# Image and text cross-attention followed by a top-two mixture of experts

A Trainium2 kernel in raw Bass, and a series of changes to it. Each change is traced through the code, then its result is given.

The kernel runs a loop over batch items in which attention, layer norm, gating and token routing of neighbouring items overlap, each engine following its own instruction stream and waiting on named semaphores. Routed rows are scattered into `slots_d`, one region per expert, and filler rows carry the out-of-range token index `far`. A second phase walks blocks of 256 rows: `sp` loads `xs`, the expert's eight weight pieces into four `raw` slots and the bias `b3s`; `act` and `dve` split each piece into high and low parts; `pe` multiplies; `pool` gathers and scatters the output rows. The number of blocks, `used`, and the tables `ebi` and `rowi` are computed on chip by `dve`. All order between engines and DMAs comes from semaphore counts such as `raw_in`, `el_done`, `share_set` and `added`.

## The inputs

The reference program's inputs, by name, type and shape:

~~~text
x: float32 [8, 112, 512]
ctx_2048: float32 [8, 375, 512]
L0_xattn_q_w: float32 [512, 512]
L0_xattn_q_b: float32 [512]
L0_xattn_k_w: float32 [512, 512]
L0_xattn_k_b: float32 [512]
L0_xattn_v_w: float32 [512, 512]
L0_xattn_v_b: float32 [512]
L0_xattn_k_img_w: float32 [512, 512]
L0_xattn_k_img_b: float32 [512]
L0_xattn_v_img_w: float32 [512, 512]
L0_xattn_v_img_b: float32 [512]
L0_xattn_o_w: float32 [512, 512]
L0_xattn_o_b: float32 [512]
L0_xattn_norm_q_w: float32 [512]
L0_xattn_norm_k_w: float32 [512]
L0_xattn_norm_k_img_w: float32 [512]
L0_ffn_W1: float32 [8, 512, 1024]
L0_ffn_b1: float32 [8, 1024]
L0_ffn_W2: float32 [8, 1024, 1024]
L0_ffn_b2: float32 [8, 1024]
L0_ffn_W3: float32 [8, 1024, 512]
L0_ffn_b3: float32 [8, 512]
L0_ffn_Wg: float32 [512, 8]
L0_ffn_bg: float32 [8]
~~~

## The kernel

This version passes the check below. Parts that the changes do not touch are left out, as marked.

~~~python
from contextlib import ExitStack
import concourse.bass as bass
from concourse import mybir
F32 = mybir.dt.float32
F32R = mybir.dt.float32r
U32 = mybir.dt.uint32
I32 = mybir.dt.int32
ALU = mybir.AluOpType
ACT = mybir.ActivationFunctionType
AX = mybir.AxisListType
P = 128
B, L, D = 8, 112, 512
NC = D // P
NH, HD = 16, 32
IMG, KEYS = 257, 375
TXT = KEYS - IMG
IMGE = IMG + 1
KT = 3
TAIL = KEYS - 2 * P
KP = KEYS + 1
TOK = L + KEYS
E, H = 8, 1024
T = B * L
BLOCK = 256
MAX_BLOCKS = (2 * T - E) // BLOCK + E
REGION = 9 * P
ROW = 528
FAR = 4096
PIECE = 2048
PIECES = 8
LN_EPS, RMS_EPS = 1e-5, 1e-6
WQ, WKI, WK, WVI, WV, WO = range(6)
V_QB, V_KB, V_KIB, V_VB, V_VIB, V_NQ, V_NK, V_NKI = range(8)
BIG = ("k0", "k1", "kt", "o", "qt", "k2", "k3", "v0", "v1", "v2")
FILL = {0: [("k0", 0, 4)], 1: [("k1", 0, 4)], 2: [("kt", 0, 2)], 3: [("kt", 2, 4)], 4: [("o", 0, 2), ("kx", 0, 1)],
# ... lines 36 to 38 left out
EVACUATE_AT = {1: ["k0"], 2: ["k1"], 4: ["kt"], 5: ["xT"], 8: ["qt"], 9: ["k2"], 12: ["v0"], 13: ["rb"], 14: ["v1"]}
CHUNKS = [range(0, 4), range(4, 8)] + [range(8 + 2 * i, 10 + 2 * i) for i in range(4)]
KEYS_AT = {14: (1, 0), 0: (2, -1), 1: (3, -1)}
ORDER = (WKI, WK, WQ, WVI, WV, WO)
WEIGHTS_AT = {2: 2, 7: 3, 11: 4, 15: 5}
KEYS_HIGH_AT = {1: 1, 5: 2, 8: 3}
KEYS_LOW_AT = {2: 1, 6: 2, 10: 3}
SQUARES_AT = {1: "k0", 2: "k1", 5: "kx", 9: "k2", 10: "k3"}
LAG = 2
FIRST, LAST, DONE = 0, B - 1, B
def tile_use(name, b):
    i = BIG.index(name)
    o = BIG.index("o")
    each = len(BIG)
    if b <= FIRST:
        g = (each - 1) * (b - FIRST + 1) + i - (i > o)
    else:
        g = 2 * (each - 1) + each * (min(b, LAST) - 1) + (i if b < LAST else b - LAST)
    return g % 2, g // 2
FULL = -(-T // BLOCK)
PARTS = (slice(0, IMGE), slice(IMG, KEYS))
FILLS = BLOCK // P
def cross_attention_moe(nc, x, ctxT, ctx_last, wT, vecs, o_b, wg, bg, experts, b12, b3, out):
    with ExitStack() as ctx:
        def sb(name, shape, dt=F32):
            return ctx.enter_context(nc.sbuf_tensor(name, shape, dt))
        def psum(name, shape):
            return ctx.enter_context(nc.psum_tensor(name, shape, F32))
        def sem(name):
            return ctx.enter_context(nc.semaphore(name))
        slots_d = nc.dram_tensor("slots_d", (E * REGION, ROW), F32).ap()
        rows_out = out.rearrange("b l d -> (b l) d")
        vlast_d = nc.dram_tensor("vlast_d", (B, D), F32).ap()
# ... lines 72 to 98 left out
        def part(n):
            off[0] += n
            return scr[:, off[0] - n:off[0]]
# ... lines 102 to 155 left out
        EH = [w2[:, i * PIECE:(i + 1) * PIECE] for i in range(4)]
        EL = [w2[:, (4 + i) * PIECE:(5 + i) * PIECE] for i in range(4)]
# ... lines 158 to 169 left out
        S = {n: sem(n) for n in (
            "vec_in", "small_in", "aggr", "held", "wh_done", "wl_done", "xl_in", "xlh", "xll", "consts", "zeroed", "zero_stored",
            "vbias_done", "nq_done", "vlast_mm", "vlast_sb", "vlast_out",
            "x_in", "c_in", "ch0_done", "ch1_done", "cl_done", "xr_in", "xr_ob", "ln1_stats", "ln1_mv", "ln1_var", "ln1_rstd", "xn_done",
            "ln2_stats", "ln2_mv", "ln2_var", "ln2_rstd", "xh_done",
            "squares", "xT_mm", "kx_mm", "q_mm", "ms_mm", "rb_mm", "xT_read", "kx_read", "q_read", "ms_read", "rb_read", "sum_a", "sum_b", "r_done", "rms_done", "q_done", "k_done", "qh_done", "ql_done", "kh_done", "kl_done",
            "s_ready", "max_done", "exp_done", "inverted", "normal_img", "normal_txt", "t_ready", "pt_done",
            "pv_ready", "a_done", "ah_done", "al_done", "x1_stored",
            "xg_done", "gate_in", "lg_done", "lg_max", "xt_done", "gate_ready", "g_exp", "g_inv", "g_weights", "g_top", "g_topi", "g_index", "g_sel", "g_mask",
            "g_sofar", "rank_ready", "rank_read", "slot_sum", "slotu_done", "table", "count_ready", "fill_ready", "filled", "slots_done", "b3_in",
            "share_set", "gathered", "row_done", "added",
            "eh_done", "el_done", "y_piece", "hid_ready", "gel_done", "hh_done", "hl_done",
            "xs_in", "xT_ready", "xTh_done", "xTl_done", "y_sb")}
        tile_ready = [sem(f"tile_ready{i}") for i in range(2)]
        tile_free = [sem(f"tile_free{i}") for i in range(2)]
        wraw_in = [sem(f"wraw_in{i}") for i in range(2)]
        raw_in = [sem(f"raw_in{i}") for i in range(4)]
        scattered = [sem(f"scattered{i}") for i in range(2)]
        vrow_in = [sem(f"vrow_in{i}") for i in range(2)]
        def taken(eng, name, b):
            bank, cnt = tile_use(name, b)
            eng.wait_ge(tile_free[bank], cnt + 1)
        block = ctx.enter_context(nc.Block())
        def bodies(body):
            for b in range(-1, DONE + 1):
                body(b, b % 2)
# ... lines 196 to 203 left out
        def _(sp):
# ... lines 205 to 220 left out
            def body(b, p):
                if has_heads(b):
                    taken(sp, "v2", b - 1)
                    sp.dma_start(vn[p][0:1, 2, :], vlast_d[b:b + 1, :]).then_inc(vrow_in[p], 16)
                if has_prep(b):
                    if b < LAST - 1:
                        sp.wait_ge(S["xh_done"], b + 2)
                        sp.dma_start(xb[0:L, :], x[b + 2]).then_inc(S["x_in"], 16)
                        next_context(b)
                if fixed(b, -1):
                    sp.wait_ge(S["zeroed"], 1)
                    for e in range(E):
                        sp.dma_start(slots_d[e * REGION:e * REGION + BLOCK, :].rearrange("(p r) d -> p r d", p=P),
                                     rows[:, 1, :].unsqueeze(1).to_broadcast([P, FILLS, ROW])).then_inc(S["zero_stored"], 16)
                    sp.wait_ge(S["vlast_sb"], 1)
                    sp.dma_start(vlast_d, vlast).then_inc(S["vlast_out"], 16)
                    sp.wait_ge(S["vlast_out"], 16)
                if fixed(b, LAST):
                    sp.wait_ge(S["pv_ready"], NC * LAST)
                    sp.wait_ge(S["cl_done"], 2 * B)
                    sp.wait_ge(S["k_done"], NC * B)
                    for pc in range(3):
                        sp.dma_start(raw[pc], experts[0, pc]).then_inc(raw_in[pc], 16)
                if has_tail(b):
                    taken(sp, "o", b)
                    sp.dma_start(out[b - 1], x1[0:L, :]).then_inc(S["x1_stored"], 16)
                if has_heads(b):
                    if has_tail(b):
                        sp.wait_ge(S["gate_ready"], b)
                    sp.dma_start(xr[0:L, :], x[b]).then_inc(S["xr_in"], 16)
            bodies(body)
            sp.wait_ge(S["pv_ready"], NC * B)
            for pc in range(3, PIECES):
                if pc >= 4:
                    sp.wait_ge(S["eh_done"], pc - 3)
                    sp.wait_ge(S["el_done"], pc - 3)
                sp.dma_start(raw[pc % 4], experts[0, pc]).then_inc(raw_in[pc % 4], 16)
            sp.wait_ge(scattered[0], 32 * (B // 2))
            sp.wait_ge(scattered[1], 32 * (B // 2))
            sp.dma_start(xs, slots_d[0:BLOCK, :].rearrange("(t p) d -> p t d", p=P)).then_inc(S["xs_in"], 16)
            sp.dma_start(b3s[:, :], b3[0:1, :].rearrange("e d -> (e d)").partition_broadcast(P)).then_inc(S["b3_in"], 16)
            used = sp.value_load(ebi[0:1, MAX_BLOCKS + 1:MAX_BLOCKS + 2], min_val=1, max_val=MAX_BLOCKS)
            with sp.Fori(0, MAX_BLOCKS) as j:
                with sp.If(j < used):
                    e = sp.value_load(ebi[0:1, bass.ds(j + 1, 1)], min_val=0, max_val=E - 1)
                    row = sp.value_load(rowi[0:1, bass.ds(j + 1, 1)], min_val=0, max_val=E * REGION - BLOCK)
                    sp.wait_ge(S["filled"], 16 * FILLS * E)
                    sp.wait_ge(S["xT_ready"], j + 1)
                    sp.wait_ge(S["share_set"], 2 * j + 2)
                    sp.dma_start(xs, slots_d[bass.ds(row, BLOCK), :].rearrange("(t p) d -> p t d", p=P)).then_inc(S["xs_in"], 16)
                    for pc in range(PIECES):
                        if pc == PIECES - 1:
                            sp.wait_ge(S["y_sb"], j + 1)
                            sp.dma_start(b3s[:, :], b3[bass.ds(e, 1), :].rearrange("e d -> (e d)").partition_broadcast(P)).then_inc(S["b3_in"], 16)
                        sp.wait_ge(S["eh_done"], PIECES * j + pc + 5)
                        sp.wait_ge(S["el_done"], PIECES * j + pc + 5)
                        sp.dma_start(raw[pc % 4], experts[bass.ds(e, 1), pc].rearrange("a p n -> (a p) n")).then_inc(raw_in[pc % 4], 16)
                    sp.wait_ge(S["added"], 32 * (j + 1))
                    sp.sem_inc(S["held"], 1)
            for slot in range(3):
                sp.wait_ge(raw_in[slot], 16 * 2 * (used + 1))
                sp.sem_inc(S["held"], 1)
            for name, value in (("xs_in", 16 * (used + 1)), ("xT_ready", used + 1), ("el_done", PIECES * used + 3),
                                ("hl_done", 16 * used + 4), ("added", 32 * used)):
                sp.wait_ge(S[name], value)
                sp.sem_inc(S["held"], 1)
            sp.wait_ge(raw_in[3], 16 * 2 * (used + 1))
            sp.sem_inc(S["held"], 1)
            sp.wait_ge(S["b3_in"], 16 * (used + 1))
            sp.sem_inc(S["held"], 1)
        @block.gpsimd
        def _(pool):
            pool.iota(iota[:, :], [[1, P]], base=0, channel_multiplier=0, allow_small_or_imprecise_dtypes=True)
            pool.iota(pidx[:, :], [[1, 1]], base=0, channel_multiplier=1, allow_small_or_imprecise_dtypes=True)
            pool.memset(ones[:, :], 1.0)
            pool.memset(mhalf[:, :], -0.5)
            pool.memset(lneps[:, :], LN_EPS).then_inc(S["consts"], 1)
            pool.dma_start(obr[:, :], o_b.rearrange("(a d) -> a d", a=1).partition_broadcast(P)).then_inc(S["small_in"], 16)
            pool.dma_start(wgs[:, :, :], wg).then_inc(S["small_in"], 16)
            pool.dma_start(bgr[:, :], bg.rearrange("(a d) -> a d", a=1).partition_broadcast(P)).then_inc(S["small_in"], 16)
            pool.dma_start(b12s[:, :, :], b12).then_inc(S["small_in"], 16)
            pool.memset(rows[:, :, :], 0.0)
            pool.memset(far[:, :], float(FAR)).then_inc(S["consts"], 1)
            pool.wait_ge(S["consts"], 2)
            pool.tensor_copy(rows[:, 1, D:D + 1].bitcast(U32), far[:, :]).then_inc(S["zeroed"], 1)
            def rstd(b_count, mv, ve, rs, tag):
                pool.wait_ge(S[tag + "_mv"], b_count)
                pool.tensor_tensor(ve[0:L, :], mv[0:L, 1:2], lneps[0:L, :], ALU.add).then_inc(S[tag + "_var"], 1)
                pool.wait_ge(S[tag + "_var"], b_count)
                pool.tensor_tensor(rs[0:L, :], ve[0:L, :], mhalf[0:L, 0:1], ALU.pow).then_inc(S[tag + "_rstd"], 1)
# ... lines 311 to 333 left out
            def attended_high(b, g):
                pool.wait_ge(S["a_done"], NC * b + g + 1)
                pool.tensor_copy(a2[:, 0, g, :], af[:, :]).then_inc(S["ah_done"], 1)
            def split_ctx_high(n, i):
                pool.wait_ge(S["c_in"], 16 * (n + 1))
                taken(pool, ("v1", "v2")[i], n - 2)
                pool.tensor_copy(c_part(cH)[i], cr[:, :, PARTS[i]]).then_inc(S[("ch0_done", "ch1_done")[i]], 1)
            def add_block(j):
                e = pool.value_load(ebi[0:1, j:j + 1], min_val=0, max_val=E - 1)
                pool.wait_ge(S["xs_in"], 16 * (j + 1))
                pool.tensor_copy(tok[:, :], xs[:, :, D].bitcast(U32)).then_inc(S["share_set"], 1)
                pool.tensor_copy(share[:, :], xs[:, :, bass.ds(e + (D + 1), 1)].rearrange("p t a -> p (t a)")).then_inc(S["share_set"], 1)
                pool.wait_ge(S["share_set"], 2 * j + 2)
                for t in range(2):
                    pool.indirect_dma_start(
                        out=sofar_out[:, t, :], out_offset=None, in_=rows_out,
                        in_offset=bass.IndirectOffsetOnAxis(ap=tok[:, t:t + 1], axis=0),
                        bounds_check=T - 1, oob_is_err=False).then_inc(S["gathered"], 16)
                for t in range(2):
                    pool.wait_ge(S["row_done"], 2 * j + t + 1)
                    pool.indirect_dma_start(
                        out=rows_out, out_offset=bass.IndirectOffsetOnAxis(ap=tok[:, t:t + 1], axis=0),
                        in_=ys[:, t, :], in_offset=None, bounds_check=T - 1, oob_is_err=False).then_inc(S["added"], 16)
                pool.wait_ge(S["added"], 32 * (j + 1))
            def scatter(r):
                pool.wait_ge(S["slotu_done"], r + 1)
                for c in range(2):
                    pool.indirect_dma_start(
                        out=slots_d, out_offset=bass.IndirectOffsetOnAxis(ap=slotu[0:L, r % 2, c:c + 1], axis=0),
                        in_=rows[0:L, r % 2, :], in_offset=None).then_inc(scattered[r % 2], 16)
            def body(b, p):
                if fixed(b, -1):
                    rstd(1, mv1, ve1, rs1, "ln1")
                for h in range(NH):
                    if h == 0 and has_prep(b) and not fixed(b, -1):
                        split_ctx_high(b + 1, 1)
                    if h in KEYS_HIGH_AT and has_heads(b):
                        split_keys(b, p, KEYS_HIGH_AT[h])
                    if h == 1 and has_prep(b) and not fixed(b, -1):
                        pool.wait_ge(S["ms_read"], b + 1)
                    if h in SQUARES_AT and has_prep(b):
                        square(SQUARES_AT[h], b, p)
                    if h == 3 and has_tail(b):
                        attended_high(b - 1, 3)
                        if fixed(b, FIRST + 1):
                            pool.wait_ge(S["small_in"], 64)
                        pool.wait_ge(S["xr_in"], 16 * b)
                        pool.tensor_tensor(xr[0:L, :], xr[0:L, :], obr[0:L, :], ALU.add).then_inc(S["xr_ob"], 1)
                    if h == 4 and has_route(b):
                        if fixed(b, FIRST + 2):
                            pool.wait_ge(S["zero_stored"], 16 * E)
                        scatter(b - 2)
                    if h in (7, 11, 15) and has_heads(b):
                        attended_high(b, (h - 7) // 4)
                    if h == 7 and has_tail(b):
                        rstd(b, mv2, ve2, rs2, "ln2")
                    if h == 9 and has_prep(b):
                        square("q", b, p)
                    if h == 12 and has_prep(b):
                        pool.wait_ge(S["ms_read"], b + 2)
                        pool.tensor_tensor(rr[:, :], msb[:, :], mhalf[:, :], ALU.pow).then_inc(S["r_done"], 1)
                    if h == 13 and has_prep(b + 1):
                        rstd(b + 3, mv1, ve1, rs1, "ln1")
                    if h == 14 and has_prep(b):
                        split_queries(b + 1, 1 - p)
                        split_keys(b + 1, 1 - p, 0)
                    if h == 14 and has_prep(b + 1):
                        split_ctx_high(b + 2, 0)
            bodies(body)
            pool.wait_ge(scattered[0], 32 * (B // 2))
            pool.memset(rows[:, 0, :], 0.0).then_inc(S["zeroed"], 1)
            pool.wait_ge(S["zeroed"], 2)
            pool.tensor_copy(rows[:, 0, D:D + 1].bitcast(U32), far[:, :]).then_inc(S["zeroed"], 1)
            scatter(LAST)
            pool.wait_ge(S["zeroed"], 3)
            pool.wait_ge(S["fill_ready"], 1)
            for t in range(FILLS):
                for e in range(E):
                    pool.indirect_dma_start(
                        out=slots_d, out_offset=bass.IndirectOffsetOnAxis(ap=fillu[:, t, e:e + 1], axis=0),
                        in_=rows[:, 0, :], in_offset=None).then_inc(S["filled"], 16)
            pool.wait_ge(S["x1_stored"], 16 * B)
            pool.wait_ge(S["slots_done"], 1)
            used = pool.value_load(ebi[0:1, MAX_BLOCKS + 1:MAX_BLOCKS + 2], min_val=1, max_val=MAX_BLOCKS)
            for j in range(MAX_BLOCKS):
                if j < E:
                    add_block(j)
                else:
                    with pool.If(used > j):
                        add_block(j)
        @block.scalar
        def _(act):
            def split_weights(i):
                act.wait_ge(wraw_in[i % 2], 16 * (i // 2 + 1))
                act.activation(wH(ORDER[i]), raw_w[i % 2], ACT.Copy).then_inc(S["wh_done"], 1)
            split_weights(0)
# ... lines 430 to 435 left out
            def evacuate(name, b, p):
# ... lines 437 to 449 left out
                if name in ("v0", "v1", "v2"):
                    t = int(name[1])
                    rows = P if t < 2 else TAIL
                    act.activation(vn[1 - p][0:rows, t, :], tiles[0:rows, bank, :], ACT.Copy).then_inc(tile_free[bank], 1)
                if name in ("qt", "kt"):
                    rows = L if name == "qt" else TXT
                    act.activation(xn[0:rows, :], tiles[0:rows, bank, :], ACT.Copy).then_inc(tile_free[bank], 1)
                if name in ("k0", "k1", "k2", "k3"):
                    c = int(name[1])
# ... lines 459 to 480 left out
            def gate_exp(r):
                act.wait_ge(S["lg_max"], r + 1)
                act.activation(ex[0:L, :], lg[0:L, :], ACT.Exp, bias=lmax[0:L, :], accum_out=gsum[0:L, :]).then_inc(S["g_exp"], 1)
            def convert(use, slot):
                act.wait_ge(raw_in[slot], 16 * (use + 1))
                act.activation(EH[slot], raw[slot], ACT.Copy).then_inc(S["eh_done"], 1)
            def body(b, p):
                for h in range(NH):
                    if fixed(b, -1) and h in WEIGHTS_AT:
                        split_weights(WEIGHTS_AT[h])
                    if h == 10 and has_prep(b):
                        evacuate("k3", b, p)
                    if h % 4 and has_heads(b):
                        weigh(b, p, h)
                    if h == 0 and has_tail(b):
                        normalise(b - 1, NH - 1)
                    if h and has_heads(b):
                        normalise(b, h - 1)
                    if h < LAG:
                        if has_tail(b):
                            take_transposed(b - 1, NH - LAG + h)
                    elif has_heads(b):
                        take_transposed(b, h - LAG)
                    if h == 0 and has_heads(b):
                        evacuate("v2", b - 1, 1 - p)
                    for name in EVACUATE_AT.get(h, ()):
                        if has_prep(b):
                            evacuate(name, b, p)
                    if h == 12 and has_tail(b):
                        act.wait_ge(S["gate_in"], b)
                        act.activation(xt, pvb[:, 0:NC * L].rearrange("p (c q) -> p c q", c=NC), ACT.Copy).then_inc(S["xt_done"], 1)
                    if h % 4 == 0 and has_heads(b):
                        weigh(b, p, h)
                    if h == 0 and has_route(b):
                        gate_exp(b - 2)
                    if fixed(b, DONE) and h == 3:
                        for pc in range(3):
                            convert(0, pc)
                    if fixed(b, -1) and h == 15:
                        act.wait_ge(S["vlast_mm"], 1)
                        act.activation(vlast, pvb[0:B, :], ACT.Copy).then_inc(S["vlast_sb"], 1)
                        act.wait_ge(S["vbias_done"], 1)
            bodies(body)
            gate_exp(LAST)
            def split_input(j):
                act.wait_ge(S["xT_ready"], j + 1)
                act.activation(xTH, xTb[:, :, :].rearrange("p b (c n) -> p (b c) n", n=BLOCK), ACT.Copy).then_inc(S["xTh_done"], 1)
            act.sem_inc(S["gel_done"], 4)
            convert(0, 3)
            act.wait_ge(S["slots_done"], 1)
            split_input(0)
            act.wait_ge(S["small_in"], 64)
            used = act.value_load(ebi[0:1, MAX_BLOCKS + 1:MAX_BLOCKS + 2], min_val=1, max_val=MAX_BLOCKS)
            with act.Fori(0, MAX_BLOCKS) as j:
                with act.If(j < used):
                    e = act.value_load(ebi[0:1, bass.ds(j, 1)], min_val=0, max_val=E - 1)
                    for pc in range(PIECES):
                        if pc < 6:
                            for m in CHUNKS[pc]:
                                act.wait_ge(S["hid_ready"], 16 * j + m + 1)
                                act.wait_ge(S["hl_done"], 16 * j + m + 1)
                                act.activation(gel[:, m % 4, :], hid[m % 4][:, 0:BLOCK], ACT.Gelu,
                                               bias=b12s[:, bass.ds(e, 1), m:m + 1].rearrange("p a o -> p (a o)")
# ... lines 544 to 552 left out
        def _(dve):
# ... lines 554 to 566 left out
            def split_ctx_low(n, i):
                dve.wait_ge(S[("ch0_done", "ch1_done")[i]], n)
                dve.tensor_tensor(c_part(cL)[i], cr[:, :, PARTS[i]], c_part(cH)[i].bitcast(F32), ALU.subtract).then_inc(S["cl_done"], 1)
# ... lines 570 to 574 left out
            def ln_apply(count, dst, src, mv, rs, tag, done):
                dve.wait_ge(S[tag + "_rstd"], count)
                dve.tensor_scalar(dst, src[0:L, :], mv[0:L, 0:1], rs[0:L, 0:1], ALU.subtract, ALU.mult).then_inc(S[done], 1)
            def split_weights(i):
                dve.wait_ge(S["wh_done"], i + 1)
                dve.tensor_tensor(wL(ORDER[i]), raw_w[i % 2], wH(ORDER[i]).bitcast(F32), ALU.subtract).then_inc(S["wl_done"], 1)
# ... lines 581 to 601 left out
            def take_x(b):
                dve.wait_ge(S["xh_done"], b + 2)
                dve.tensor_tensor(xs2[:, 1, :, :], pvb[:, 0:NC * L].rearrange("p (c q) -> p c q", c=NC),
                                  xs2[:, 0, :, :].bitcast(F32), ALU.subtract).then_inc(S["xT_read"], 1)
            def take_q(b, p):
                dve.wait_ge(S["q_mm"], b + 2)
                dve.tensor_tensor(qn[:, 1 - p, :, :], pvb[:, 0:NC * L].rearrange("p (c q) -> p c q", c=NC),
                                  vec[:, V_QB, :].unsqueeze(2).to_broadcast([P, NC, L]), ALU.add).then_inc(S["q_read"], 1)
# ... lines 610 to 613 left out
            def take_ms(b):
                dve.wait_ge(S["ms_mm"], b + 2)
                dve.tensor_scalar(msb[:, :], pvb[:, 0:4], 1.0 / D, RMS_EPS, ALU.mult, ALU.add).then_inc(S["ms_read"], 1)
# ... lines 617 to 622 left out
            def add_squares(b, i):
                dve.wait_ge(S["squares"], (NC + 2) * (b + 2) - 1 + i)
                dve.tensor_tensor(sq[:, i, :], sq[:, i, :], sq[:, i + 2, :], ALU.add).then_inc(S["sum_a"], 1)
            def add_sums(b):
                dve.wait_ge(S["sum_a"], 2 * (b + 2))
                dve.tensor_tensor(sq[:, 0, :], sq[:, 0, :], sq[:, 1, :], ALU.add).then_inc(S["sum_b"], 1)
            def split_keys_low(b, p, c):
                dve.wait_ge(S["kh_done"], NC * b + c + 1)
                dve.tensor_tensor(kL[:, c % 2, :], kn[p][:, c, :], kH[:, c % 2, :].bitcast(F32), ALU.subtract).then_inc(S["kl_done"], 1)
            def split_queries_low(b, p):
                dve.wait_ge(S["qh_done"], b + 1)
                dve.tensor_tensor(qL, qn[:, p, :, :], qH.bitcast(F32), ALU.subtract).then_inc(S["ql_done"], 1)
            def maxima(b, g, i):
                dve.wait_ge(S["s_ready"], NC * b + g + 1)
                of = nmax[0:L, g % 2, 2 * i:2 * i + 2, :]
                dve.tensor_reduce(of[:, :, 0], scores[0:L, 2 * i:2 * i + 2, 0:IMG], AX.X, ALU.max, negate=True)
                dve.tensor_reduce(of[:, :, 1], scores[0:L, 2 * i:2 * i + 2, IMG:KEYS], AX.X, ALU.max, negate=True).then_inc(S["max_done"], 1)
            def invert_sums(b, h):
                dve.wait_ge(S["exp_done"], NH * b + h + 1)
# ... lines 642 to 646 left out
            def attended(b, g):
                dve.wait_ge(S["pv_ready"], NC * b + g + 1)
                dve.tensor_scalar(af[:, :], pvb[:, 0:L], vbias[:, g:g + 1], None, ALU.add).then_inc(S["a_done"], 1)
            def attended_low(b, g):
                dve.wait_ge(S["ah_done"], NC * b + g + 1)
                dve.tensor_tensor(a2[:, 1, g, :], af[:, :], a2[:, 0, g, :].bitcast(F32), ALU.subtract).then_inc(S["al_done"], 1)
            def convert(q, slot):
                dve.wait_ge(S["eh_done"], q + 1)
                dve.tensor_tensor(EL[slot], raw[slot], EH[slot].bitcast(F32), ALU.subtract).then_inc(S["el_done"], 1)
            bc = lambda ap, shape: ap.to_broadcast(shape)
            def gate_weights(r):
# ... lines 658 to 660 left out
                dve.wait_ge(S["g_inv"], r + 1)
                dve.tensor_scalar(weights_of(r % 2), ex[0:L, :], grec[0:L, 0:1], None, ALU.mult).then_inc(S["g_weights"], 1)
                dve.wait_ge(S["g_weights"], r + 1)
                dve.max(top[0:L, :], weights_of(r % 2)).then_inc(S["g_top"], 1)
            def gate_choice(r):
                dve.wait_ge(S["g_top"], r + 1)
# ... lines 667 to 674 left out
            def gate_slots(r):
                dve.wait_ge(S["rank_ready"], r + 1)
                dve.tensor_tensor(pick[0:L], bc(pvb[0:L, 0:E].unsqueeze(1), [L, 2, E]), sel[0:L], ALU.mult).then_inc(S["rank_read"], 1)
                dve.tensor_tensor(sofar[0:L, :], sofar[0:L, :], msk[0:L, :], ALU.add).then_inc(S["g_sofar"], 1)
                dve.wait_ge(S["rank_read"], r + 1)
                dve.tensor_reduce(slotf[0:L, :], pick[0:L], AX.X, ALU.add).then_inc(S["slot_sum"], 1)
                dve.wait_ge(S["slot_sum"], r + 1)
                dve.tensor_copy(slotu[0:L, r % 2, :], slotf[0:L, :]).then_inc(S["slotu_done"], 1)
            def table_constants():
                number8 = iota[:, 0:E]
# ... lines 685 to 687 left out
                for k in range(FULL):
                    last = dve.tensor_scalar(steps_at[:, :, k], number8, float(REGION), float(k * BLOCK), ALU.mult, ALU.add)
                last.then_inc(S["table"], 1)
            def body(b, p):
                for h in range(NH):
# ... lines 693 to 732 left out
                        dve.wait_ge(tile_free[tile_use("o", b)[0]], tile_use("o", b)[1] + 1)
                        ln_stats(b, x1, st2, mv2, "ln2")
                    if h == 9 and has_prep(b):
                        take_q(b, p)
                    if h == 8 and has_tail(b):
                        if b > 2:
                            dve.wait_ge(scattered[1 - p], 32 * ((b - 1) // 2))
                        ln_apply(b, rows[0:L, 1 - p, 0:D], x1, mv2, rs2, "ln2", "xg_done")
                    if h == 11 and has_prep(b):
                        take_ms(b)
                    if h == 12 and has_prep(b + 1):
                        dve.wait_ge(S["x_in"], 16 * (b + 3))
                        ln_stats(b + 3, xb, st1, mv1, "ln1")
# ... lines 746 to 748 left out
                    if h == 15 and has_tail(b):
                        dve.wait_ge(S["gate_ready"], b)
                        dve.tensor_tensor(lg[0:L, :], pvb[0:L, 0:E], bgr[0:L, :], ALU.add).then_inc(S["lg_done"], 1)
                        dve.wait_ge(S["lg_done"], b)
                        dve.tensor_reduce(lmax[0:L, :], lg[0:L, :], AX.X, ALU.max, negate=True).then_inc(S["lg_max"], 1)
                    if h == 15 and has_prep(b + 1):
                        ln_apply(b + 3, xb[0:L, :], xb, mv1, rs1, "ln1", "xn_done")
                        split_ctx_low(b + 3, 0)
                    if h == 1 and has_route(b):
                        gate_weights(b - 2)
                    if h == 2 and has_route(b):
                        gate_choice(b - 2)
                    if h == 3 and has_route(b):
                        gate_slots(b - 2)
                    if h == 12 and fixed(b, DONE):
                        table_constants()
                    if fixed(b, DONE) and h in (2, 3, 8):
                        convert((2, 3, 8).index(h), (2, 3, 8).index(h))
                    if h == 0 and fixed(b, FIRST):
                        dve.wait_ge(S["small_in"], 64)
                        dve.wait_ge(S["zero_stored"], 16 * E)
            bodies(body)
            gate_weights(LAST)
            gate_choice(LAST)
            gate_slots(LAST)
            steps = [1]
            def after(ins):
                steps[0] += 1
                ins.then_inc(S["table"], 1)
                dve.wait_ge(S["table"], steps[0])
            dve.wait_ge(S["table"], 1)
            dve.wait_ge(S["count_ready"], 1)
            dve.tensor_tensor(fillm, ptb[:, 0:E], steps_at[:, :, 1], ALU.max)
            after(dve.tensor_tensor(begun, bc(ptb[:, 0:E].unsqueeze(2), [P, E, FULL]), steps_at, ALU.is_gt))
            dve.tensor_tensor(fillf, bc(fillm.unsqueeze(1), [P, FILLS, E]), bc(places.unsqueeze(2), [P, FILLS, E]), ALU.add)
            after(dve.tensor_reduce(nblk, begun, AX.X, ALU.add))
            dve.tensor_copy(fillu[:, :, :], fillf).then_inc(S["fill_ready"], 1)
            after(dve.tensor_scalar(nblk, nblk, 1.0, None, ALU.max))
            after(dve.tensor_tensor(upto, notbelow, bc(nblk.unsqueeze(1), [P, E, E]), ALU.mult))
            after(dve.tensor_reduce(ends, upto, AX.X, ALU.add))
            after(dve.tensor_tensor(cmpb[0:1], bc(ends[0:1, :].unsqueeze(1), [1, 16, E]), bc(iota[0:1, 0:16].unsqueeze(2), [1, 16, E]), ALU.is_le))
            dve.tensor_tensor(before[0:1], cmpb[0:1], bc(nblk[0:1, :].unsqueeze(1), [1, 16, E]), ALU.mult)
            after(dve.tensor_reduce(ebf[0:1, :], cmpb[0:1], AX.X, ALU.add))
            dve.tensor_reduce(begins[0:1, :], before[0:1], AX.X, ALU.add)
# ... lines 793 to 795 left out
            dve.tensor_copy(rowi[0:1, :], rowf[0:1, :])
            after(dve.tensor_copy(ebf[0:1, MAX_BLOCKS + 1:MAX_BLOCKS + 2], ends[0:1, E - 1:E]))
            dve.tensor_copy(ebi[0:1, :], ebf[0:1, :]).then_inc(S["slots_done"], 1)
            def split_input(j):
                dve.wait_ge(S["xTh_done"], j + 1)
                dve.tensor_tensor(xTL, xTb[:, :, :].rearrange("p b (c n) -> p (b c) n", n=BLOCK), xTH.bitcast(F32), ALU.subtract).then_inc(S["xTl_done"], 1)
            convert(3, 3)
            dve.sem_inc(S["hl_done"], 4)
            split_input(0)
            used = dve.value_load(ebi[0:1, MAX_BLOCKS + 1:MAX_BLOCKS + 2], min_val=1, max_val=MAX_BLOCKS)
            with dve.Fori(0, MAX_BLOCKS) as j:
                with dve.If(j < used):
                    for pc in range(PIECES):
                        if pc < 6:
                            for m in CHUNKS[pc]:
# ... lines 811 to 814 left out
                                dve.tensor_tensor(hL[lay][:, c, :], gel[:, m % 4, :], hH[lay][:, c, :].bitcast(F32),
                                                  ALU.subtract).then_inc(S["hl_done"], 1)
                        if pc == PIECES - 1:
                            dve.wait_ge(S["y_piece"], 2 * j + 2)
                            dve.wait_ge(S["b3_in"], 16 * (j + 1))
                            dve.tensor_tensor(ys, yb[:, :, :], b3s[:, :].unsqueeze(1).to_broadcast([P, 2, D]), ALU.add).then_inc(S["y_sb"], 1)
                            dve.wait_ge(S["gathered"], 32 * (j + 1))
                            dve.wait_ge(S["y_sb"], j + 1)
                            for t in range(2):
                                dve.scalar_tensor_tensor(ys[:, t, :], ys[:, t, :], share[:, t:t + 1], sofar_out[:, t, :],
                                                         ALU.mult, ALU.add).then_inc(S["row_done"], 1)
                        convert(PIECES * j + pc + 4, pc % 4)
                        if pc == 5:
                            split_input(j + 1)
        @block.tensor
        def _(pe):
            def three(out, wh, wl, xh, xl, start, stop):
                pe.matmul(out, wh, xh, start=start, stop=False)
                pe.matmul(out, wh, xl, start=False, stop=False)
                return pe.matmul(out, wl, xh, start=False, stop=stop)
            def stage(name, lo, hi, b, p):
                n = b + 1
                if name in ("xT", "kx", "q"):
# ... lines 838 to 840 left out
                    else:
                        if name == "kx" and has_route(b):
                            pe.wait_ge(S["rank_read"], b - 1)
                        taken(pe, "qt" if name == "q" else "kt", b)
                        if has_heads(b):
# ... lines 846 to 933 left out
            def attend(b, p, g):
# ... lines 935 to 941 left out
                if g == 0 and has_route(b) and not has_prep(b):
                    pe.wait_ge(S["rank_read"], b - 1)
                if g == 3 and has_tail(b):
                    pe.wait_ge(S["lg_done"], b)
# ... lines 946 to 953 left out
            def rank(r):
                pe.wait_ge(S["g_mask"], r + 1)
                if r:
                    pe.wait_ge(S["g_sofar"], r)
                pe.matmul(pvb[0:L, 0:E], upper[0:L, 0:L], msk[0:L, :], start=True, stop=False)
                pe.matmul(pvb[0:L, 0:E], ones[0:L, 0:L], sofar[0:L, :], start=False, stop=True).then_inc(S["rank_ready"], 1)
            def body(b, p):
                if fixed(b, -1):
                    pe.wait_ge(S["nq_done"], 3)
                    pe.wait_ge(S["wl_done"], 1)
                for h in range(NH):
                    if h % 4 == 0 and has_heads(b):
                        score(b, p, h // 4)
                    if h < LAG:
                        if has_tail(b):
                            transpose(b - 1, NH - LAG + h)
                    elif has_heads(b):
                        transpose(b, h - LAG)
                    if h == 2 and has_tail(b):
                        attend(b - 1, 1 - p, 3)
                    if h in (6, 10, 14) and has_heads(b):
                        attend(b, p, (h - 6) // 4)
                    if h == 12 and has_tail(b):
                        pe.wait_ge(S["xg_done"], b)
                        pe.wait_ge(S["a_done"], NC * b + 2 * has_heads(b))
                        if has_prep(b):
                            pe.wait_ge(S["ms_read"], b + 2)
                        if fixed(b, DONE):
                            pe.wait_ge(S["rank_read"], b - 1)
                        for c in range(NC):
                            mm = pe.transpose(pvb[:, c * L:(c + 1) * L], rows[0:L, 1 - p, c * P:(c + 1) * P], ident[0:L, 0:L])
                        mm.then_inc(S["gate_in"], 1)
                    if h == 15 and has_tail(b):
                        pe.wait_ge(S["xt_done"], b)
                        pe.wait_ge(S["a_done"], NC * b + 3 * has_heads(b))
                        for c in range(NC):
                            mm = pe.matmul(pvb[0:L, 0:E], xt[:, c, :], wgs[:, c, :], start=(c == 0), stop=(c == NC - 1))
                        mm.then_inc(S["gate_ready"], 1)
                    if h == 3 and has_route(b):
                        pe.wait_ge(S["a_done"], NC * b)
                        rank(b - 2)
                    for name, lo, hi in FILL[h]:
                        if has(name, b):
                            if fixed(b, -1) and lo == 0 and name in ("kt", "qt", "v0", "v2"):
                                pe.wait_ge(S["wl_done"], 2 + ("kt", "qt", "v0", "v2").index(name))
                            stage(name, lo, hi, b, p)
                    if h == 0 and fixed(b, FIRST):
                        pe.wait_ge(S["small_in"], 64)
                    if h == 5 and fixed(b, FIRST):
                        pe.wait_ge(S["wl_done"], 6)
                if fixed(b, -1):
                    pe.wait_ge(S["xll"], 1)
                    pe.wait_ge(S["rb_read"], 1)
                    wh, wl = wv(WVI)
                    for c in range(NC):
                        pe.matmul(pvb[0:B, :], xl2[:, 0, c, :], wh[:, c, :], start=(c == 0), stop=False)
                        pe.matmul(pvb[0:B, :], xl2[:, 0, c, :], wl[:, c, :], start=False, stop=False)
                        mm = pe.matmul(pvb[0:B, :], xl2[:, 1, c, :], wh[:, c, :], start=False, stop=(c == NC - 1))
                    mm.then_inc(S["vlast_mm"], 1)
                    pe.wait_ge(S["vlast_sb"], 1)
            bodies(body)
            pe.wait_ge(S["lg_done"], B)
            rank(LAST)
            pe.wait_ge(S["g_sofar"], B)
            pe.matmul(ptb[:, 0:E], ones[0:L, :], sofar[0:L, :], start=True, stop=True).then_inc(S["count_ready"], 1)
            pe.wait_ge(S["slots_done"], 1)
            def turn(j):
                pe.wait_ge(S["xs_in"], 16 * (j + 1))
                pe.wait_ge(S["xTl_done"], j)
                for c in range(NC):
# ... lines 1024 to 1029 left out
            with pe.Fori(0, MAX_BLOCKS) as j:
                with pe.If(j < used):
                    pe.wait_ge(S["xTl_done"], j + 1)
                    for pc in range(PIECES):
                        pe.wait_ge(S["el_done"], PIECES * j + pc + 1)
                        slot = pc % 4
                        if pc < 6:
# ... lines 1037 to 1040 left out
                            for i in range(per):
                                m = 4 * pc + i if pc < 2 else 8 + 2 * (pc - 2) + i
                                pe.wait_ge(S["gel_done"], 16 * j + m + 1)
                                for c in range(K):
                                    if pc == 2 and i == 0:
                                        pe.wait_ge(S["hl_done"], 16 * j + c + 5)
                                    mm = three(hid[m % 4][:, 0:BLOCK], wh[:, c, i * P:(i + 1) * P], wl[:, c, i * P:(i + 1) * P],
                                               vh[:, c, :], vl[:, c, :], c == 0, c == K - 1)
                                mm.then_inc(S["hid_ready"], 1)
                        else:
# ... lines 1051 to 1054 left out
                            for i in range(4):
                                f = 4 * (pc - 6) + i
                                pe.wait_ge(S["hl_done"], 16 * j + 8 + f + 5)
                                for t in range(2):
                                    h_hi, h_lo = hH[1][:, f, t * P:(t + 1) * P], hL[1][:, f, t * P:(t + 1) * P]
# ... lines 1060 to 1063 left out
def kernel(**inputs):
# ... lines 1065 to 1070 left out
    def col(v):
        return v.reshape(NC, P).T
    def wt(w):
        return w.T.reshape(NC, P, D).transpose(1, 0, 2).reshape(P, NC * D)
# ... lines 1075 to 1095 left out
    for i, v in enumerate(ins):
        v = _np.ascontiguousarray(v)
        arrays[f"in_{i}_dram"] = v
        args.append(nc.dram_tensor(f"in_{i}_dram", v.shape, _mybir.dt.from_np(v.dtype), kind="ExternalInput").ap())
    args.append(nc.dram_tensor("out_0_dram", (B, L, D), _mybir.dt.float32, kind="ExternalOutput").ap())
# ... lines 1101 to 1104 left out
~~~

## The check

Each version is built for the chip and then run in the instruction-level simulator with its race detector on. The run must end, and the outputs must be finite and agree with the reference within bounds. A version can fail by a data race (a PSUM bank conflict among them), a semaphore race, a deadlock, NaN or inf, wrong values, a read of memory that it has not written, or a refusal by the build. The simulator fills memory that was never written with NaN and refuses most reads of bytes that still belong to an earlier tile.

## Change 1, to the kernel above

~~~diff
--- before.py
+++ after.py
@@ -268,26 +268,13 @@
                     sp.wait_ge(S["xT_ready"], j + 1)
                     sp.wait_ge(S["share_set"], 2 * j + 2)
                     sp.dma_start(xs, slots_d[bass.ds(row, BLOCK), :].rearrange("(t p) d -> p t d", p=P)).then_inc(S["xs_in"], 16)
-                    for pc in range(PIECES):
-                        if pc == PIECES - 1:
-                            sp.wait_ge(S["y_sb"], j + 1)
-                            sp.dma_start(b3s[:, :], b3[bass.ds(e, 1), :].rearrange("e d -> (e d)").partition_broadcast(P)).then_inc(S["b3_in"], 16)
-                        sp.wait_ge(S["eh_done"], PIECES * j + pc + 5)
-                        sp.wait_ge(S["el_done"], PIECES * j + pc + 5)
-                        sp.dma_start(raw[pc % 4], experts[bass.ds(e, 1), pc].rearrange("a p n -> (a p) n")).then_inc(raw_in[pc % 4], 16)
-                    sp.wait_ge(S["added"], 32 * (j + 1))
-                    sp.sem_inc(S["held"], 1)
-            for slot in range(3):
-                sp.wait_ge(raw_in[slot], 16 * 2 * (used + 1))
+            for slot in range(4):
+                sp.wait_ge(raw_in[slot], 16 * (2 * used + 1))
                 sp.sem_inc(S["held"], 1)
             for name, value in (("xs_in", 16 * (used + 1)), ("xT_ready", used + 1), ("el_done", PIECES * used + 3),
-                                ("hl_done", 16 * used + 4), ("added", 32 * used)):
+                                ("hl_done", 16 * used + 4), ("added", 32 * used), ("b3_in", 16 * used)):
                 sp.wait_ge(S[name], value)
                 sp.sem_inc(S["held"], 1)
-            sp.wait_ge(raw_in[3], 16 * 2 * (used + 1))
-            sp.sem_inc(S["held"], 1)
-            sp.wait_ge(S["b3_in"], 16 * (used + 1))
-            sp.sem_inc(S["held"], 1)
         @block.gpsimd
         def _(pool):
             pool.iota(iota[:, :], [[1, P]], base=0, channel_multiplier=0, allow_small_or_imprecise_dtypes=True)
@@ -338,6 +325,14 @@
                 pool.wait_ge(S["c_in"], 16 * (n + 1))
                 taken(pool, ("v1", "v2")[i], n - 2)
                 pool.tensor_copy(c_part(cH)[i], cr[:, :, PARTS[i]]).then_inc(S[("ch0_done", "ch1_done")[i]], 1)
+            def fill_overflow():
+                pool.wait_ge(S["zeroed"], 3)
+                pool.wait_ge(S["fill_ready"], 1)
+                for t in range(FILLS):
+                    for e in range(E):
+                        pool.indirect_dma_start(
+                            out=slots_d, out_offset=bass.IndirectOffsetOnAxis(ap=fillu[:, t, e:e + 1], axis=0),
+                            in_=rows[:, 0, :], in_offset=None).then_inc(S["filled"], 16)
             def add_block(j):
                 e = pool.value_load(ebi[0:1, j:j + 1], min_val=0, max_val=E - 1)
                 pool.wait_ge(S["xs_in"], 16 * (j + 1))
@@ -349,6 +344,8 @@
                         out=sofar_out[:, t, :], out_offset=None, in_=rows_out,
                         in_offset=bass.IndirectOffsetOnAxis(ap=tok[:, t:t + 1], axis=0),
                         bounds_check=T - 1, oob_is_err=False).then_inc(S["gathered"], 16)
+                if j == 0:
+                    fill_overflow()
                 for t in range(2):
                     pool.wait_ge(S["row_done"], 2 * j + t + 1)
                     pool.indirect_dma_start(
@@ -379,7 +376,7 @@
                             pool.wait_ge(S["small_in"], 64)
                         pool.wait_ge(S["xr_in"], 16 * b)
                         pool.tensor_tensor(xr[0:L, :], xr[0:L, :], obr[0:L, :], ALU.add).then_inc(S["xr_ob"], 1)
-                    if h == 4 and has_route(b):
+                    if h == (8 if fixed(b, DONE) else 4) and has_route(b):
                         if fixed(b, FIRST + 2):
                             pool.wait_ge(S["zero_stored"], 16 * E)
                         scatter(b - 2)
@@ -799,8 +796,10 @@
             def split_input(j):
                 dve.wait_ge(S["xTh_done"], j + 1)
                 dve.tensor_tensor(xTL, xTb[:, :, :].rearrange("p b (c n) -> p (b c) n", n=BLOCK), xTH.bitcast(F32), ALU.subtract).then_inc(S["xTl_done"], 1)
-            convert(3, 3)
+            convert(1, 1)
+            convert(2, 2)
             dve.sem_inc(S["hl_done"], 4)
+            dve.sem_inc(S["y_sb"], 1)
             split_input(0)
             used = dve.value_load(ebi[0:1, MAX_BLOCKS + 1:MAX_BLOCKS + 2], min_val=1, max_val=MAX_BLOCKS)
             with dve.Fori(0, MAX_BLOCKS) as j:
@@ -819,11 +818,14 @@
                             dve.wait_ge(S["b3_in"], 16 * (j + 1))
                             dve.tensor_tensor(ys, yb[:, :, :], b3s[:, :].unsqueeze(1).to_broadcast([P, 2, D]), ALU.add).then_inc(S["y_sb"], 1)
                             dve.wait_ge(S["gathered"], 32 * (j + 1))
-                            dve.wait_ge(S["y_sb"], j + 1)
+                            dve.wait_ge(S["y_sb"], j + 2)
                             for t in range(2):
                                 dve.scalar_tensor_tensor(ys[:, t, :], ys[:, t, :], share[:, t:t + 1], sofar_out[:, t, :],
                                                          ALU.mult, ALU.add).then_inc(S["row_done"], 1)
-                        convert(PIECES * j + pc + 4, pc % 4)
+                        if pc == 0:
+                            convert(PIECES * j + 3, 3)
+                        if pc < PIECES - 1:
+                            convert(PIECES * j + pc + 4, pc % 4)
                         if pc == 5:
                             split_input(j + 1)
         @block.tensor
@@ -989,7 +991,7 @@
                         for c in range(NC):
                             mm = pe.matmul(pvb[0:L, 0:E], xt[:, c, :], wgs[:, c, :], start=(c == 0), stop=(c == NC - 1))
                         mm.then_inc(S["gate_ready"], 1)
-                    if h == 3 and has_route(b):
+                    if h == (6 if fixed(b, DONE) else 3) and has_route(b):
                         pe.wait_ge(S["a_done"], NC * b)
                         rank(b - 2)
                     for name, lo, hi in FILL[h]:
~~~

The change drops the `raw` and `b3s` loads and the `added` wait from `sp`'s block loop, renumbers its closing waits, moves `convert` calls and a `y_sb` count in `dve`, calls `fill_overflow` in the first `add_block`, and shifts the last in-loop `rank` and `scatter`. Two things are to be checked: whether `raw_in` and `b3_in` reach every awaited count, and whether each `el_done` count matches its `EL` piece.

Before the loop `sp` loads pieces 0 to 7 of `experts[0]`, so each `raw_in` ends at 32, and one `b3s` load takes `b3_in` to 16. The loop now adds to neither. `nblk` is at least 1 for each of 8 experts, so `used` is at least 8. `dve` lacks `b3_in` 32 at j = 1, and `sp`'s closing wait on `raw_in[slot]` asks for at least 272. Both counts are never reached, but they are asked for only in or after the loop.

`dve`'s body still converts pieces 0, 1 and 2, taking `el_done` to 3. At 2, `sp` may load piece 5 into `raw[1]`. Then comes a second `convert(1, 1)`, whose `el_done` 4 should stand for `EL[3]`. It waits for `eh_done` >= 2, which rests on `raw_in[1]` >= 16; no wait ahead of this read asks for 32. It can read `raw[1]` while piece 5 is still being written: a data race ahead of the loop.

`fill_overflow` also repeats filler writes that `pool` still issues earlier, but `pool` reaches it only after `slots_done`, which `dve` signals just before this `convert`, and after it has issued the gathers.

Verdict: it fails with a data race.

Result: the version failed with a data race.

~~~text
RaceCondition: Single-core race (core 0)
READ(scr) without proper synchronization with prior op WRITE(scr) that updates raw_in1 to 32, but this READ only waited on raw_in1 >= 16. The prior op is SDMA packets on HWDGE queue of SP (qSPDynamicHW) engines 0,1,2,3,4,5,6,7,8,9,10,11,12,13,14,15 (#62 on engine 0).
Prior Instruction I-184 :  SP DMACopy wait:S[el_done]>=2 out=[dt.float32@scr_set+5088:[[14304, 128], [1, 2048]]] in=[dt.float32@in_8_dram_set+1310720:[[2048, 128], [1, 2048]]] queue=qSPDynamicHW mode=Copy oob_is_err=True cce_op=AluOpType.bypass single_packet=False ant_dge_precooked=True  update:S[raw_in1]+=16
[cut]
~~~

## Change 2, to the kernel above

~~~diff
--- before.py
+++ after.py
@@ -338,23 +338,6 @@
                 pool.wait_ge(S["c_in"], 16 * (n + 1))
                 taken(pool, ("v1", "v2")[i], n - 2)
                 pool.tensor_copy(c_part(cH)[i], cr[:, :, PARTS[i]]).then_inc(S[("ch0_done", "ch1_done")[i]], 1)
-            def add_block(j):
-                e = pool.value_load(ebi[0:1, j:j + 1], min_val=0, max_val=E - 1)
-                pool.wait_ge(S["xs_in"], 16 * (j + 1))
-                pool.tensor_copy(tok[:, :], xs[:, :, D].bitcast(U32)).then_inc(S["share_set"], 1)
-                pool.tensor_copy(share[:, :], xs[:, :, bass.ds(e + (D + 1), 1)].rearrange("p t a -> p (t a)")).then_inc(S["share_set"], 1)
-                pool.wait_ge(S["share_set"], 2 * j + 2)
-                for t in range(2):
-                    pool.indirect_dma_start(
-                        out=sofar_out[:, t, :], out_offset=None, in_=rows_out,
-                        in_offset=bass.IndirectOffsetOnAxis(ap=tok[:, t:t + 1], axis=0),
-                        bounds_check=T - 1, oob_is_err=False).then_inc(S["gathered"], 16)
-                for t in range(2):
-                    pool.wait_ge(S["row_done"], 2 * j + t + 1)
-                    pool.indirect_dma_start(
-                        out=rows_out, out_offset=bass.IndirectOffsetOnAxis(ap=tok[:, t:t + 1], axis=0),
-                        in_=ys[:, t, :], in_offset=None, bounds_check=T - 1, oob_is_err=False).then_inc(S["added"], 16)
-                pool.wait_ge(S["added"], 32 * (j + 1))
             def scatter(r):
                 pool.wait_ge(S["slotu_done"], r + 1)
                 for c in range(2):
@@ -416,11 +399,23 @@
             pool.wait_ge(S["slots_done"], 1)
             used = pool.value_load(ebi[0:1, MAX_BLOCKS + 1:MAX_BLOCKS + 2], min_val=1, max_val=MAX_BLOCKS)
             for j in range(MAX_BLOCKS):
-                if j < E:
-                    add_block(j)
-                else:
-                    with pool.If(used > j):
-                        add_block(j)
+                with pool.If(used > j):
+                    e = pool.value_load(ebi[0:1, j:j + 1], min_val=0, max_val=E - 1)
+                    pool.wait_ge(S["xs_in"], 16 * (j + 1))
+                    pool.tensor_copy(tok[:, :], xs[:, :, D].bitcast(U32)).then_inc(S["share_set"], 1)
+                    pool.tensor_copy(share[:, :], xs[:, :, bass.ds(e + (D + 1), 1)].rearrange("p t a -> p (t a)")).then_inc(S["share_set"], 1)
+                    pool.wait_ge(S["share_set"], 2 * j + 2)
+                    for t in range(2):
+                        pool.indirect_dma_start(
+                            out=sofar_out[:, t, :], out_offset=None, in_=rows_out,
+                            in_offset=bass.IndirectOffsetOnAxis(ap=tok[:, t:t + 1], axis=0),
+                            bounds_check=T - 1, oob_is_err=False).then_inc(S["gathered"], 16)
+                    for t in range(2):
+                        pool.wait_ge(S["row_done"], 2 * j + t + 1)
+                        pool.indirect_dma_start(
+                            out=rows_out, out_offset=bass.IndirectOffsetOnAxis(ap=tok[:, t:t + 1], axis=0),
+                            in_=ys[:, t, :], in_offset=None, bounds_check=T - 1, oob_is_err=False).then_inc(S["added"], 16)
+                    pool.wait_ge(S["added"], 32 * (j + 1))
         @block.scalar
         def _(act):
             def split_weights(i):
@@ -783,7 +778,7 @@
             dve.tensor_tensor(fillf, bc(fillm.unsqueeze(1), [P, FILLS, E]), bc(places.unsqueeze(2), [P, FILLS, E]), ALU.add)
             after(dve.tensor_reduce(nblk, begun, AX.X, ALU.add))
             dve.tensor_copy(fillu[:, :, :], fillf).then_inc(S["fill_ready"], 1)
-            after(dve.tensor_scalar(nblk, nblk, 1.0, None, ALU.max))
+            after(dve.tensor_scalar(nblk[:, 0:1], nblk[:, 0:1], 1.0, None, ALU.max))
             after(dve.tensor_tensor(upto, notbelow, bc(nblk.unsqueeze(1), [P, E, E]), ALU.mult))
             after(dve.tensor_reduce(ends, upto, AX.X, ALU.add))
             after(dve.tensor_tensor(cmpb[0:1], bc(ends[0:1, :].unsqueeze(1), [1, 16, E]), bc(iota[0:1, 0:16].unsqueeze(2), [1, 16, E]), ALU.is_le))
~~~

The change applies the minimum of one block in `nblk` to the first expert only, and writes `add_block` inline in the `pool` loop with every block under `pool.If(used > j)`. Two things are to be checked: whether `ends`, `ebi` and `rowi` name the right expert and row when another expert has no block, and whether `pool` runs exactly the blocks that the other engines run.

`ends` adds up `nblk` under the mask `notbelow`, `cmpb` marks each expert with `ends` at or below block k, and `ebf` counts the marks. An expert with no block has the same `ends` as the one before it, so both marks appear at the same k and `ebf` steps over it. In `before` it contributes 0, so `begins` does not move. The diff touches no other line on the path to `ebi` and `rowi`. Expert 0 keeps at least one block, so `ebi[0]` is 0 and `used` is at least 1. That agrees with the first loads, `experts[0, pc]`, `b3[0:1, :]` and `slots_d[0:BLOCK, :]`. The write to `nblk[:, 0:1]` stands between two `after` waits, so it is ordered.

`pool` takes `used` from `ebi[0:1, MAX_BLOCKS + 1:MAX_BLOCKS + 2]` and enters block j when `used > j`; `sp`, `act`, `dve` and `pe` enter it when `j < used`. With `used` below 8, `pool` skips the same blocks as they do. Each entered block adds 2 to `share_set` and 32 to each of `gathered` and `added`, which meets `2 * j + 2`, `32 * (j + 1)` and the closing `32 * used`.

Verdict: it passes the check.

Result: the version passed the check.

## Change 3, on top of change 2

~~~diff
--- before.py
+++ after.py
@@ -338,6 +338,23 @@
                 pool.wait_ge(S["c_in"], 16 * (n + 1))
                 taken(pool, ("v1", "v2")[i], n - 2)
                 pool.tensor_copy(c_part(cH)[i], cr[:, :, PARTS[i]]).then_inc(S[("ch0_done", "ch1_done")[i]], 1)
+            def add_block(j):
+                e = pool.value_load(ebi[0:1, j:j + 1], min_val=0, max_val=E - 1)
+                pool.wait_ge(S["xs_in"], 16 * (j + 1))
+                pool.tensor_copy(tok[:, :], xs[:, :, D].bitcast(U32)).then_inc(S["share_set"], 1)
+                pool.tensor_copy(share[:, :], xs[:, :, bass.ds(e + (D + 1), 1)].rearrange("p t a -> p (t a)")).then_inc(S["share_set"], 1)
+                pool.wait_ge(S["share_set"], 2 * j + 2)
+                for t in range(2):
+                    pool.indirect_dma_start(
+                        out=sofar_out[:, t, :], out_offset=None, in_=rows_out,
+                        in_offset=bass.IndirectOffsetOnAxis(ap=tok[:, t:t + 1], axis=0),
+                        bounds_check=T - 1, oob_is_err=False).then_inc(S["gathered"], 16)
+                for t in range(2):
+                    pool.wait_ge(S["row_done"], 2 * j + t + 1)
+                    pool.indirect_dma_start(
+                        out=rows_out, out_offset=bass.IndirectOffsetOnAxis(ap=tok[:, t:t + 1], axis=0),
+                        in_=ys[:, t, :], in_offset=None, bounds_check=T - 1, oob_is_err=False).then_inc(S["added"], 16)
+                pool.wait_ge(S["added"], 32 * (j + 1))
             def scatter(r):
                 pool.wait_ge(S["slotu_done"], r + 1)
                 for c in range(2):
@@ -778,7 +795,7 @@
             dve.tensor_tensor(fillf, bc(fillm.unsqueeze(1), [P, FILLS, E]), bc(places.unsqueeze(2), [P, FILLS, E]), ALU.add)
             after(dve.tensor_reduce(nblk, begun, AX.X, ALU.add))
             dve.tensor_copy(fillu[:, :, :], fillf).then_inc(S["fill_ready"], 1)
-            after(dve.tensor_scalar(nblk[:, 0:1], nblk[:, 0:1], 1.0, None, ALU.max))
+            after(dve.tensor_scalar(nblk, nblk, 1.0, None, ALU.max))
             after(dve.tensor_tensor(upto, notbelow, bc(nblk.unsqueeze(1), [P, E, E]), ALU.mult))
             after(dve.tensor_reduce(ends, upto, AX.X, ALU.add))
             after(dve.tensor_tensor(cmpb[0:1], bc(ends[0:1, :].unsqueeze(1), [1, 16, E]), bc(iota[0:1, 0:16].unsqueeze(2), [1, 16, E]), ALU.is_le))
~~~

The change restores the minimum of one block for every expert in `nblk` and defines `add_block` again, while the `pool` loop keeps its inline body under `pool.If(used > j)`. Two things are to be checked: whether a block of an expert without tokens leaves `rows_out` unchanged, and whether the inline loop keeps `share_set`, `gathered` and `added` in step with the other engines for every block up to `used`.

`sp` first stores `rows[:, 1, :]` over the 256 rows from `e * REGION` of every expert: zeros, with `far` = 4096 in column D. If an expert gets no token, its block loads these rows. `tok` is then 4096 and `share` is 0. Both indirect DMAs carry `bounds_check=T - 1`, which is 895, and `oob_is_err=False`, so no row of `rows_out` is written. The store is ordered before the load: `pool` waits for `zero_stored` >= 128 before its first `scatter`, its filler DMAs come later in its program, and `sp` waits for `filled` >= 256 before each `xs` load in its loop. The first `xs` load, ahead of the loop, waits for both `scattered` counts at 128, which stand for scatters issued after that `zero_stored` wait.

With every `nblk` at least 1, `used` lies between 8 and MAX_BLOCKS = 14. The inline loop covers j = 0 to 13 and enters when `used > j`, the same blocks for which the others test `j < used`. Each entered block adds 2 to `share_set`, 32 to `gathered` and 32 to `added`. `sp` asks for `2 * j + 2` and `32 * (j + 1)`, and `dve` asks for `gathered` at `32 * (j + 1)`; all are met exactly. The restored `add_block` has no caller and issues nothing.

Verdict: it passes the check.

Result: the version passed the check.
